# A change to a kernel

A Trainium2 kernel in raw Bass. Each change is traced through the code before it is run; then its result is given, and at the end why.

## The inputs

The reference program's inputs, by name, type and shape:

~~~text
L0_attn_x: float32 [8, 512, 128]
L0_attn_ln0_g: float32 [128]
L0_attn_ln0_b: float32 [128]
L0_attn_ln1_g: float32 [128]
L0_attn_ln1_b: float32 [128]
L0_attn_time_decay: float32 [128]
L0_attn_time_first: float32 [128]
L0_attn_tm_k: float32 [128]
L0_attn_tm_v: float32 [128]
L0_attn_tm_r: float32 [128]
L0_attn_Wk: float32 [128, 128]
L0_attn_Wv: float32 [128, 128]
L0_attn_Wr: float32 [128, 128]
L0_attn_Wo: float32 [128, 128]
L0_attn_cm_k: float32 [128]
L0_attn_cm_r: float32 [128]
L0_attn_Wck: float32 [128, 512]
L0_attn_Wcv: float32 [512, 128]
L0_attn_Wcr: float32 [128, 128]
L0_ffn_ln1_g: float32 [128]
L0_ffn_ln1_b: float32 [128]
L0_ffn_ln2_g: float32 [128]
L0_ffn_ln2_b: float32 [128]
L0_ffn_Wq: float32 [128, 128]
L0_ffn_Wk: float32 [128, 128]
L0_ffn_Wv: float32 [128, 128]
L0_ffn_Wo: float32 [128, 128]
L0_ffn_Wg: float32 [128, 8]
L0_ffn_W1: float32 [8, 128, 512]
L0_ffn_b1: float32 [8, 512]
L0_ffn_W2: float32 [8, 512, 128]
L0_ffn_b2: float32 [8, 128]
~~~

## The kernel

This version passes the check below. Parts that the changes do not touch are left out, as marked.

~~~python
from contextlib import ExitStack
import concourse.bass as bass
from concourse import mybir
F32 = mybir.dt.float32
F32R = mybir.dt.float32r
U32 = mybir.dt.uint32
ALU = mybir.AluOpType
ACT = mybir.ActivationFunctionType
AX_X = mybir.AxisListType.X
P = 128
EPS = 1e-5
VEC = ["L0_attn_ln0_g", "L0_attn_ln0_b", "L0_attn_ln1_g", "L0_attn_ln1_b", "L0_attn_time_decay",
       "L0_attn_time_first", "L0_attn_tm_k", "L0_attn_tm_v", "L0_attn_tm_r", "L0_attn_cm_k",
       "L0_attn_cm_r", "L0_ffn_ln1_g", "L0_ffn_ln1_b", "L0_ffn_ln2_g", "L0_ffn_ln2_b"]
SQUARE = ["L0_attn_Wk", "L0_attn_Wv", "L0_attn_Wr", "L0_attn_Wo", "L0_attn_Wcr",
# ... lines 16 to 18 left out
        self.sem, self.per, self.start = handle, per, start
    def at(self, b, k):
        return b * self.per + (k + self.start)
    def due(self, b, k):
        return not isinstance(b, int) or self.at(b, k) > self.start
class Chain:
    def __init__(self, engine, handle, per):
        self.engine, self.sem, self.per = engine, handle, per
    def begin(self, b, k=0):
        self.b, self.k = b, k
    def step(self, instruction):
        self.k += 1
        instruction.then_inc(self.sem, 1)
    def wait(self):
        self.engine.wait_ge(self.sem, self.b * self.per + self.k)
    def link(self, instruction):
        self.step(instruction)
        self.wait()
    def end(self):
        assert self.k == self.per, (self.sem, self.k, self.per)
def build(nc, t, out):
    x = t["L0_attn_x"]
    B, T, C = x.shape
# ... lines 42 to 44 left out
    E = t["L0_ffn_Wg"].shape[1]
    H, DH = 16, C // 16
    G = 4
    NG = H // G
# ... lines 49 to 53 left out
    assert C == P and T == 512 and E == 8 and NF == 4
    with ExitStack() as ctx:
        def sb(name, shape, dt=F32):
            return ctx.enter_context(nc.sbuf_tensor(name, shape, dt))
        def bank(name, shape):
            return ctx.enter_context(nc.psum_tensor(name, shape, F32))
        def sig(name, per=1, start=0):
            return Signal(ctx.enter_context(nc.semaphore(name)), per, start)
        def sem(name):
            return ctx.enter_context(nc.semaphore(name))
        sq = {n: sb(n, [P, C]) for n in SQUARE}
        wck = sb("wck", [P, F])
        wcv = sb("wcv", [P, NF, C])
        wg = sb("wg", [P, E])
        b2 = sb("b2", [E, C])
        w1h = sb("w1h", [P, E, F], F32R)
        w1l = sb("w1l", [P, E, F], F32R)
        w2 = sb("w2", [P, E, NF, C])
        NV = len(VEC)
        rows = sb("rows", [NV + E * NF, P])
# ... lines 74 to 79 stand in the diff
        idle_act = sb("idle_act", [P, 1])
        idle_dve = sb("idle_dve", [P, 1])
        wdec = sb("wdec", [P, 1])
        wrow = sb("wrow", [P, T])
        col = {n: cols[:, i:i + 1] for i, n in enumerate(VEC)}
        X = sb("X", [P, NT, C])
        Z0 = sb("Z0", [P, NT, C])
        ZA = sb("ZA", [P, NT, C])
        XA = sb("XA", [P, T + 1])
        D = sb("D", [P, T])
        MK = sb("MK", [P, T])
        MV = sb("MV", [P, T])
# ... lines 92 to 94 left out
        R = sb("R", [P, T])
        PP = sb("PP", [P, T + 1])
        EE = sb("EE", [P, 4, T])
        EV = sb("EV", [P, T])
        AA = sb("AA", [P, T + 1])
        BB = sb("BB", [P, T + 1])
        N2 = K
        D1 = D
        DD = EV
        N1 = EV
        GT = MV
        Y1 = sb("Y1", [P, NT, C])
        KK = EE
        RT = Z0
# ... lines 109 to 115 left out
        Q1 = sb("Q1", [P, NG, T], F32R)
# ... lines 117 to 138 left out
        w1 = H1[:, :, :, :].rearrange("p a f t -> p (a f t)").rearrange("p (e f) -> p e f", e=E)
# ... lines 140 to 142 left out
        EX = sb("EX", [P, NT, E])
        PR = sb("PR", [P, NT, E])
# ... lines 145 to 147 left out
        K0 = sb("K0", [P, NT, E])
        K1 = sb("K1", [P, NT, E])
        g1 = sb("g1", [P, NT])
        g2 = sb("g2", [P, NT])
        WT = sb("WT", [P, NT, E])
        WTT = CXT[0:E, :]
        psA = bank("psA", [P, T])
# ... lines 155 to 159 left out
        s_vec = sem("s_vec")
        s_sq = sem("s_sq")
        s_w1 = sem("s_w1")
        s_w2 = sem("s_w2")
        s_ident = sem("s_ident")
        s_const = sem("s_const")
        s_colT = sem("s_colT")
        s_cols = sem("s_cols")
# ... lines 168 to 174 stand in the diff
        def use(b, name):
            late, at = turns_late(name), USES.index(name)
            if not isinstance(b, int):
                before = use(3, name) - 3 * len(USES)
                return b * len(USES) + before
            own = b + late
            return sum(0 <= n - turns_late(u) < B and (n < own or i < at)
                       for n in range(-1, own + 1) for i, u in enumerate(USES))
        a_full = sem("a_full")
        a_taken = sem("a_taken")
# ... lines 185 to 189 left out
        hd_ready = sig("hd_ready")
        hmix_ready = sig("hmix_ready", 3)
        a_stats = sig("a_stats", 2)
        a_rstd = sig("a_rstd", 2)
        za_ready = sig("za_ready", 2)
        d_ready = sig("d_ready")
        mix_ready = sig("mix_ready", 2)
        args_ready = sig("args_ready")
# ... lines 198 to 205 stand in the diff
        NS = NG * NT * G
        s_full = sig("s_full", NS)
        s_taken = sig("s_taken", NS)
        t_full = sig("t_full", NS)
        t_taken = sig("t_taken", NS)
        m_ready = sig("m_ready", NG)
        v_full = sig("v_full", NG * NT)
        c_full = sig("c_full", NG)
        ct_ready = sig("ct_ready", NG)
        cx_ready = sig("cx_ready", NG)
        kept = sig("kept")
        X_CTX, X_OUT, X_ROWS, X_LOGITS, X_GATE, X_BIAS = range(6)
        x_full = sig("x_full", 6)
        x_taken = sig("x_taken", 6)
        h_full = sig("h_full", E * NF)
# ... lines 221 to 227 stand in the diff
            if s < 6:
                return []
            if s < 30:
                return [divmod(s - 6, NT)]
            return [(6, 2 * (s - 30)), (6, 2 * (s - 30) + 1)]
        c_stats = sig("c_stats")
        c_rstd = sig("c_rstd")
        zm_ready = sig("zm_ready")
# ... lines 236 to 239 left out
        dve_h, dve_a, dve_c = sem("dve_h"), sem("dve_a"), sem("dve_c")
        dve_m, dve_x = sem("dve_m"), sem("dve_x")
        pool_h, pool_a, pool_c = sem("pool_h"), sem("pool_a"), sem("pool_c")
# ... lines 243 to 248 left out
        def apart(engine):
            i = int(engine is nc.gpsimd)
            idle_turn[i] = (idle_turn[i] + 1) % 16
            unread = idle[:, i, idle_turn[i]:idle_turn[i] + 1]
            if engine is nc.gpsimd:
                engine.tensor_tensor(unread, half[:, 0:1], half[:, 0:1], ALU.mult)
            else:
                engine.tensor_copy(unread, half[:, 0:1])
# ... lines 257 to 267 left out
        def extras(s, *parts):
            for b, table in parts:
                if b is not None:
                    for step in table.get(s, ()):
                        step(b)
        block = ctx.enter_context(nc.Block())
        @block.sync
        def _(sp):
            for i, n in enumerate(VEC):
                sp.dma_start(rows[i:i + 1, :], t[n].rearrange("(a n) -> a n", a=1)).then_inc(s_vec, 16)
            sp.dma_start(rows[NV:NV + E * NF, :],
                         t["L0_ffn_b1"].rearrange("e (c p) -> (e c) p", p=P)).then_inc(s_vec, 16)
            def load(b):
                if x_used.due(b, 0):
                    sp.wait_ge(x_used.sem, x_used.at(b, 0))
                sp.dma_start(X[:, :, :], x[b].rearrange("(c p) n -> p c n", p=P)).then_inc(x_in.sem, 16)
            def store(b):
                sp.wait_ge(y_taken.sem, y_taken.at(b, E))
# ... lines 286 to 288 left out
            for n in SQUARE:
# ... lines 290 to 294 left out
            sp.dma_start(w1, t["L0_ffn_W1"].rearrange("e p f -> p e f")).then_inc(s_w1, 16)
            sp.dma_start(w2[:, :, :, :], t["L0_ffn_W2"].rearrange("e (c p) n -> p e c n", p=P)).then_inc(s_w2, 16)
            load(1)
            load(2)
            with sp.Fori(2, B - 1) as n:
                load(n + 1)
                store(n - 2)
# ... lines 302 to 308 stand in the diff
            pool.wait_ge(s_ident, 1)
# ... lines 310 to 315 stand in the diff
            pool.memset(PP[:, 0:1], NEG).then_inc(s_const, 1)
            pool.memset(AA[:, 0:1], 0.0).then_inc(s_const, 1)
            pool.memset(BB[:, 0:1], 0.0).then_inc(s_const, 1)
            pool.memset(QA[:, :, :, RS:HW], 0.0).then_inc(s_const, 1)
            pool.memset(KA[:, :, :, RM:HW], 0.0).then_inc(s_const, 1)
            pool.memset(KA[:, :, :, RS:RM], 1.0).then_inc(s_const, 1)
            pool.memset(VA[:, :, :, DH + 1:HW], 0.0).then_inc(s_const, 1)
# ... lines 323 to 329 stand in the diff
                own.link(pool.tensor_scalar(rs[:, 1, :], var, EPS, None, ALU.add))
                last = pool.tensor_tensor(rs[:, 0, :], rs[:, 1, :], half[:, :], ALU.pow)
                if not both:
                    return last
                own.link(last)
                own.link(pool.tensor_tensor(rs[:, 1, :], rs[:, 0, :], rs[:, 0, :], ALU.mult))
                own.step(pool.tensor_tensor(rs[:, 1, :], rs[:, 1, :], var, ALU.mult))
                own.wait()
                apart(pool)
                own.link(pool.tensor_scalar(rs[:, 1, :], rs[:, 1, :], EPS, None, ALU.add))
                own.link(pool.tensor_tensor(rs[:, 2, :], rs[:, 1, :], half[:, :], ALU.pow))
                return pool.tensor_tensor(rs[:, 3, :], rs[:, 2, :], rs[:, 0, :], ALU.mult)
# ... lines 342 to 344 left out
            def head_norm(b):
                own_h.begin(b)
                pool.wait_ge(h_stats.sem, h_stats.at(b, 1))
                apart(pool)
                rstd(own_h, mvH, rsH, True).then_inc(h_rstd.sem, 1)
                own_h.end()
            def head_shift(b):
                shift(b, "ZA").then_inc(hd_ready.sem, 1)
            def head_sigmoid(b):
                pool.wait_ge(a_taken, use(b, "R") + 1)
                apart(pool)
                pool.tensor_scalar(R[:, :], R[:, :], 0.5, 0.5, ALU.mult, ALU.add).then_inc(r_ready.sem, 1)
# ... lines 357 to 364 stand in the diff
            def tail_shift(b):
                shift(b, "xc").then_inc(d_ready.sem, 1)
            def square(b):
                for f in range(NF):
                    pool.wait_ge(a_taken, use(b, f"kk{f}") + 1)
                    pool.tensor_tensor(KK[:, f, :], KK[:, f, :], KK[:, f, :], ALU.mult).then_inc(kk_ready.sem, 1)
            def norm_2(b):
                pool.wait_ge(a_stats.sem, a_stats.at(b, 2))
                apart(pool)
                rstd(own_a, mvA, rsA, True).then_inc(a_rstd.sem, 1)
                own_a.end()
            def copy_k(b):
                pool.wait_ge(hi_ready.sem, hi_ready.at(b, 1))
                apart(pool)
                pool.tensor_copy(KA[:, :, :, 2 * DH:RS], KA[:, :, :, 0:DH]).then_inc(hi_copied.sem, 1)
            def copy_q(b):
                pool.wait_ge(hi_ready.sem, hi_ready.at(b, 2))
                apart(pool)
                pool.tensor_copy(QA[:, :, :, DH:2 * DH], QA[:, :, :, 0:DH]).then_inc(hi_copied.sem, 1)
            def keep(b):
# ... lines 385 to 387 left out
                pool.tensor_tensor(XZ[:, :, :], X1[:, :, :], Z1[:, :, :], ALU.add)
                pool.tensor_scalar(Z1b[:, :, :], Z1[:, :, :], 1.0, None, ALU.mult).then_inc(kept.sem, 1)
            def c_norm(b):
                own_c.begin(b)
                pool.wait_ge(c_stats.sem, c_stats.at(b, 1))
                apart(pool)
                rstd(own_c, mvC, rsC, False).then_inc(c_rstd.sem, 1)
                own_c.end()
# ... lines 396 to 408 stand in the diff
            act.wait_ge(s_colT, 1)
            act.activation(cols[:, :], psA[:, 0:NV + E * NF], ACT.Copy).then_inc(s_cols, 1)
            act.wait_ge(s_cols, 1)
            act.activation(wdec[:, :], col["L0_attn_time_decay"], ACT.Exp).then_inc(s_dec, 1)
            act.wait_ge(s_const, N_CONST)
            act.activation(idle_act[:, :], half[:, 0:1], ACT.Copy).then_inc(h_taken.sem, 1)
            def affine(dst, src, g, c):
                return act.activation(dst, src, ACT.Identity, bias=col[c], scale=col[g])
            def head_rows(b):
                act.wait_ge(a_full, use(b, "ZA") + 1)
                affine(XA[:, 1:T + 1], psA[:, :], "L0_attn_ln0_g", "L0_attn_ln0_b").then_inc(a_taken, 1)
            def head_k(b):
                act.wait_ge(a_full, use(b, "K") + 1)
                act.activation(K[:, :], psA[:, :], ACT.Copy).then_inc(a_taken, 1)
            def head_v(b):
                act.wait_ge(a_full, use(b, "V") + 1)
                act.activation(V[:, :], psA[:, :], ACT.Copy).then_inc(a_taken, 1)
            def head_r(b):
                act.wait_ge(a_full, use(b, "R") + 1)
                act.activation(R[:, :], psA[:, :], ACT.Tanh, scale=0.5).then_inc(a_taken, 1)
            def wkv_exps(b):
                act.wait_ge(args_ready.sem, args_ready.at(b, 1))
                act.activation(EE[:, :, :], EE[:, :, :], ACT.Exp).then_inc(exps_ready.sem, 1)
            def rows_1(b):
                act.wait_ge(a_full, use(b, "xc") + 1)
                affine(XA[:, 1:T + 1], psA[:, :], "L0_attn_ln1_g", "L0_attn_ln1_b").then_inc(a_taken, 1)
            def relu(f):
                def step(b):
                    act.wait_ge(a_full, use(b, f"kk{f}") + 1)
                    act.activation(KK[:, f, :], psA[:, :], ACT.Relu).then_inc(a_taken, 1)
                return step
            def receptance(b):
                act.wait_ge(a_full, use(b, "rr") + 1)
                act.activation(RT[:, :, :], tokens(psA[:, :]), ACT.Tanh, scale=0.5).then_inc(a_taken, 1)
            def rows_2(b):
                act.wait_ge(a_full, use(b, "zh") + 1)
                affine(HT[:, :], psA[:, :], "L0_ffn_ln1_g", "L0_ffn_ln1_b").then_inc(a_taken, 1)
            def take_kt(g):
                def step(b):
# ... lines 448 to 453 stand in the diff
                act.wait_ge(a_full, use(b, "v") + 1)
                act.activation(VA[:, :, :, 0:DH], heads(psA[:, :]), ACT.Copy).then_inc(a_taken, 1)
            def q2(b, g):
                act.wait_ge(a_full, use(b, f"q2_{g}") + 1)
                act.activation(Q2[:, g % 2, :], psA[:, :], ACT.Copy).then_inc(a_taken, 1)
            def exps(b, g, c, j):
                n = g * NT * G + c * G + j
# ... lines 461 to 465 left out
            def c_ctx(b):
                act.wait_ge(x_full.sem, x_full.at(b, X_CTX + 1))
                act.activation(CXT[:, :], psX[:, :], ACT.Copy).then_inc(x_taken.sem, 1)
            def c_norm(b):
# ... lines 470 to 472 left out
            def c_gate(b):
                act.wait_ge(x_taken.sem, x_taken.at(b, X_LOGITS + 1))
                act.activation(EX[:, :, :], EX[:, :, :], ACT.Exp).then_inc(ex_ready.sem, 1)
            def c_gate_t(b):
                act.wait_ge(x_full.sem, x_full.at(b, X_GATE + 1))
                act.activation(WTT, psX[0:E, :], ACT.Copy).then_inc(x_taken.sem, 1)
            def gelu(b, e, f):
                if e >= 2 and f == 0:
                    act.wait_ge(y_full.sem, y_full.at(b, e - 1))
                act.wait_ge(h_full.sem, h_full.at(b, e * NF + f + 1))
# ... lines 483 to 490 stand in the diff
                    g, k = divmod(s, PER)
                    for i in range(2):
                        extras(s + i / 2, (post, POST), (head, HEAD), (tail, TAIL))
                        if k < NT and core is not None:
                            exps(core, g, k, 2 * i)
                            exps(core, g, k, 2 * i + 1)
                        if k >= NT and post is not None:
                            gelu(post, 2 * g + (k - NT) // 2, (k - NT) % 2 * 2 + i)
                        if k == 5 and i == 0:
                            nxt = core if g + 1 < NG else tail
                            if nxt is not None:
                                q2(nxt, (g + 1) % NG)
                if core is not None:
                    c_ctx(core)
            over(act, turn)
        @block.tensor
        def _(pe):
            pe.wait_ge(s_ident, 2)
            pe.wait_ge(s_vec, N_VEC)
            pe.transpose(psA[:, 0:NV + E * NF], rows[:, :], ident[0:NV + E * NF, 0:NV + E * NF]).then_inc(s_colT, 1)
            pe.wait_ge(s_cols, 1)
            pe.wait_ge(s_const, N_CONST)
            pe.wait_ge(s_sq, N_SQ)
# ... lines 514 to 521 left out
            def head_rows(b):
                pe.wait_ge(zh_ready.sem, zh_ready.at(b, 1))
                if not isinstance(b, int) or b > 0:
                    pe.wait_ge(a_taken, use(b, "ZA"))
                transposes(psA, ZA).then_inc(a_full, 1)
            def head_k(b):
                pe.wait_ge(hmix_ready.sem, hmix_ready.at(b, 1))
                pe.wait_ge(a_taken, use(b, "K"))
                pe.matmul(psA[:, :], sq["L0_attn_Wk"][:, :], MK[:, :], start=True, stop=True).then_inc(a_full, 1)
            def head_v(b):
                pe.wait_ge(hmix_ready.sem, hmix_ready.at(b, 2))
                pe.wait_ge(a_taken, use(b, "V"))
                pe.matmul(psA[:, :], sq["L0_attn_Wv"][:, :], MV[:, :], start=True, stop=True).then_inc(a_full, 1)
            def head_r(b):
                pe.wait_ge(hmix_ready.sem, hmix_ready.at(b, 3))
                pe.wait_ge(a_taken, use(b, "R"))
                pe.matmul(psA[:, :], sq["L0_attn_Wr"][:, :], MR[:, :], start=True, stop=True).then_inc(a_full, 1)
            def time_mix_out(b):
                pe.wait_ge(g_ready.sem, g_ready.at(b, 1))
                pe.wait_ge(a_taken, use(b, "wo"))
                to_tokens(psA, GT, sq["L0_attn_Wo"][:, :]).then_inc(a_full, 1)
            def rows_1(b):
                pe.wait_ge(za_ready.sem, za_ready.at(b, 1))
                pe.wait_ge(a_taken, use(b, "xc"))
                transposes(psA, ZA).then_inc(a_full, 1)
            def channel_mix_in(f):
                def step(b):
                    if f == 0:
                        pe.wait_ge(mix_ready.sem, mix_ready.at(b, 1))
                    pe.wait_ge(a_taken, use(b, f"kk{f}"))
                    pe.matmul(psA[:, :], chunk(wck, f), MK[:, :], start=True, stop=True).then_inc(a_full, 1)
                return step
            def receptance(b):
                pe.wait_ge(mix_ready.sem, mix_ready.at(b, 2))
                pe.wait_ge(a_taken, use(b, "rr"))
                to_tokens(psA, MR, sq["L0_attn_Wcr"][:, :]).then_inc(a_full, 1)
            def channel_mix_out():
                for c in range(NT):
                    for f in range(NF):
                        last = pe.matmul(chunk(psA, c), chunk(KK[:, f, :], c), wcv[:, f, :],
                                         start=(f == 0), stop=(f == NF - 1))
                return last
            def channel_mix(b):
                pe.wait_ge(kk_ready.sem, kk_ready.at(b, NF))
                pe.wait_ge(a_taken, use(b, "kv"))
                channel_mix_out().then_inc(a_full, 1)
            def rows_2(b):
                pe.wait_ge(za_ready.sem, za_ready.at(b, 2))
                pe.wait_ge(a_taken, use(b, "zh"))
                transposes(psA, ZA).then_inc(a_full, 1)
            def project_k(b):
                pe.wait_ge(a_taken, use(b, "zh") + 1)
                pe.wait_ge(a_taken, use(b, "k"))
                to_tokens(psA, HT, sq["L0_ffn_Wk"][:, :]).then_inc(a_full, 1)
            def project_q(b):
                pe.wait_ge(a_taken, use(b, "q"))
                to_tokens(psA, HT, sq["L0_ffn_Wq"][:, :]).then_inc(a_full, 1)
            def project_v(b):
                pe.wait_ge(a_taken, use(b, "v"))
                to_tokens(psA, HT, sq["L0_ffn_Wv"][:, :]).then_inc(a_full, 1)
            def turn_k(g):
                def step(b):
                    pe.wait_ge(hi_copied.sem, hi_copied.at(b, 1))
                    pe.wait_ge(a_taken, use(b, f"kt{g}"))
                    transposes(psA, KA[:, :, g * G:(g + 1) * G, :].rearrange("p c h w -> p c (h w)")).then_inc(a_full, 1)
                return step
            def turn_q(g):
                def step(b):
                    pe.wait_ge(hi_copied.sem, hi_copied.at(b, 2))
                    pe.wait_ge(a_taken, use(b, f"qt{g}"))
                    transposes(psA, QA[:, :, g * G:(g + 1) * G, :].rearrange("p c h w -> p c (h w)")).then_inc(a_full, 1)
                return step
            def score(b, g, u):
                c, j = divmod(u, G)
                n = g * NT * G + u
                if u == 0:
                    pe.wait_ge(a_taken, use(b, f"qt{g}") + 1)
# ... lines 599 to 601 left out
                pe.matmul(psS[:, n % 2, :], chunk(Q1[r, g, :], c), KT[r, g, :],
                          start=True, stop=True).then_inc(s_full.sem, 1)
            def q2(b, g):
                pe.wait_ge(m_ready.sem, m_ready.at(b, g + 1))
                pe.wait_ge(a_taken, use(b, f"q2_{g}"))
                transposes(psA, QA[:, :, g * G:(g + 1) * G, :].rearrange("p c h w -> p c (h w)")).then_inc(a_full, 1)
            def score_t(b, post, g, c, j):
                n = g * NT * G + c * G + j
                if c == 0 and j == 0:
                    pe.wait_ge(a_taken, use(b, f"q2_{g}") + 1)
                    if post is not None and h_taken.due(post, 2 * NF * g):
                        pe.wait_ge(h_taken.sem, h_taken.at(post, 2 * NF * g))
# ... lines 614 to 633 left out
            def c_ctx(b):
# ... lines 635 to 641 left out
            def c_norm(b):
# ... lines 643 to 645 left out
            def c_logits(b):
                pe.wait_ge(x_taken.sem, x_taken.at(b, X_LOGITS))
                for c in range(NT):
                    last = pe.matmul(psX[:, c * E:(c + 1) * E], chunk(MT, c), wg[:, :], start=True, stop=True)
                last.then_inc(x_full.sem, 1)
            def c_gate(b):
                pe.wait_ge(wt_ready.sem, wt_ready.at(b, 1))
                pe.wait_ge(x_taken.sem, x_taken.at(b, X_GATE))
                for c in range(NT):
                    last = pe.transpose(chunk(psX[0:E, :], c), WT[:, c, :], ident[:, :])
                last.then_inc(x_full.sem, 1)
            def c_bias(b):
                pe.wait_ge(x_taken.sem, x_taken.at(b, X_BIAS))
                to_tokens(psX, WTT, b2[:, :]).then_inc(x_full.sem, 1)
            def hidden(b, core, e, f):
# ... lines 661 to 663 left out
                if n % (2 * NF) == 0 and core is not None:
                    pe.wait_ge(t_taken.sem, t_taken.at(core, (n // (2 * NF) + 1) * NT * G))
# ... lines 666 to 673 left out
                pe.matmul(bank, w1h[:, e, w], ML[:, :], start=False, stop=True).then_inc(h_full.sem, 1)
            def expert(b, e, c, f):
                if c == 0 and f == 0:
                    pe.wait_ge(s_w2, 16)
                    pe.wait_ge(h_taken.sem, h_taken.at(b, (e + 1) * NF))
                    pe.wait_ge(y_taken.sem, y_taken.at(b, e))
                last = pe.matmul(chunk(psY, c), chunk(H1[:, e % 2, f, :], c), w2[:, e, f, :],
                                 start=(f == 0), stop=(f == NF - 1))
# ... lines 682 to 690 stand in the diff
                for s in slots:
                    g, k = divmod(s, PER)
                    nxt = core if g + 1 < NG else tail
                    tiles = score_tiles(k) if nxt is not None else ()
                    chunks = expert_chunks(s) if post is not None else ()
                    early = [(e, c) for e, c in chunks if c == NT - 1 or s == SLOTS - 1]
                    late = [(e, c) for e, c in chunks if c == 0 or s == SLOTS - 2]
                    mid = [(e, c) for e, c in chunks if (e, c) not in early + late]
                    for e, c in early:
                        for f in range(NF):
                            expert(post, e, c, f)
                    extras(s, (post, POST), (head, HEAD), (tail, TAIL))
                    if k < NT:
                        for j in range(G):
                            if core is not None:
                                score_t(core, post, g, k, j)
                            if j >= G - len(tiles):
                                score(nxt, (g + 1) % NG, tiles[j - G + len(tiles)])
                            for e, c in mid:
                                expert(post, e, c, j)
                            if k and j == 1 and core is not None:
                                times_v(core, g, k - 1)
                            if j == 1:
                                extras(s + 0.5, (post, POST), (head, HEAD), (tail, TAIL))
                    else:
                        if k == NT and core is not None:
                            times_v(core, g, NT - 1)
                        if k == 5 and nxt is not None:
                            q2(nxt, (g + 1) % NG)
                        if post is not None:
                            hidden(post, core, 2 * g + (k - NT) // 2, (k - NT) % 2 * 2)
                        for u in tiles:
                            score(nxt, (g + 1) % NG, u)
                        for e, c in mid:
                            for f in range(NF):
                                expert(post, e, c, f)
                        extras(s + 0.5, (post, POST), (head, HEAD), (tail, TAIL))
                        if post is not None:
                            hidden(post, core, 2 * g + (k - NT) // 2, (k - NT) % 2 * 2 + 1)
                        if k == 5 and core is not None:
                            context(core, g)
                    for e, c in late:
                        for f in range(NF):
                            expert(post, e, c, f)
                if core is not None:
                    c_ctx(core)
                if post is not None:
                    for c in range(NT):
                        for f in range(NF):
                            expert(post, E - 1, c, f)
            over(pe, turn)
# ... lines 742 to 748 stand in the diff
            dve.wait_ge(s_dec, 1)
            dve.tensor_scalar(wdec[:, :], wdec[:, :], -1.0, None, ALU.mult).then_inc(s_wrow, 1)
            dve.memset(wrow[:, :], 0.0).then_inc(s_wrow, 1)
            dve.wait_ge(s_wrow, 2)
            dve.tensor_scalar(wrow[:, :], wrow[:, :], wdec[:, 0:1], None, ALU.add).then_inc(s_wrow, 1)
            dve.wait_ge(s_wrow, 3)
            dve.wait_ge(s_const, N_CONST)
            dve.tensor_copy(idle_dve[:, :], half[:, 0:1]).then_inc(y_taken.sem, 1)
# ... lines 757 to 761 left out
            def stats(own, src, st, mv):
                for c in range(NT):
                    last = dve.bn_stats(st[:, c, :], src[:, c, :])
                own.step(last)
                own.wait()
                apart(dve)
# ... lines 768 to 770 left out
            def normed(dst, src, mv, rs):
                for c in range(NT):
                    last = dve.tensor_scalar(dst[:, c, :], src[:, c, :], mv[:, c, 0:1], rs[:, c:c + 1],
                                             ALU.subtract, ALU.mult)
                return last
            def mix(dst, name):
                return dve.scalar_tensor_tensor(out=dst[:, :], in0=D[:, :], scalar=col[name], in1=XA[:, 0:T],
                                                op0=ALU.mult, op1=ALU.add)
            def head_stats(b):
                own_h.begin(b)
                dve.wait_ge(x_in.sem, x_in.at(b, 16))
                stats(own_h, X, stH, mvH).then_inc(h_stats.sem, 1)
            def head_norm(b):
                dve.wait_ge(h_rstd.sem, h_rstd.at(b, 1))
                normed(ZA, X, mvH, rsH[:, 3, :]).then_inc(zh_ready.sem, 1)
                normed(Z0, X, mvH, rsH[:, 0, :])
            def head_mixes(b):
# ... lines 788 to 790 left out
            def wkv_args(b):
                dve.wait_ge(a_taken, use(b, "K") + 1)
                own_h.link(dve.tensor_tensor_scan(PP[:, 1:T + 1], wrow[:, :], K[:, :], NEG, ALU.add, ALU.max))
                dve.scalar_tensor_tensor(out=EE[:, 0, :], in0=PP[:, 0:T], scalar=wdec[:, 0:1], in1=PP[:, 1:T + 1],
                                         op0=ALU.add, op1=ALU.subtract)
                dve.tensor_tensor(EE[:, 1, :], K[:, :], PP[:, 1:T + 1], ALU.subtract)
                own_h.link(dve.scalar_tensor_tensor(out=DD[:, :], in0=K[:, :], scalar=col["L0_attn_time_first"],
                                                    in1=PP[:, 0:T], op0=ALU.add, op1=ALU.subtract))
                dve.tensor_scalar(EE[:, 2, :], DD[:, :], 0.0, -1.0, ALU.max, ALU.mult)
                dve.tensor_scalar(EE[:, 3, :], DD[:, :], 0.0, None, ALU.min).then_inc(args_ready.sem, 1)
                own_h.end()
            def wkv_scans(b):
# ... lines 803 to 821 stand in the diff
                dve.wait_ge(a_taken, use(b, "wo") + 1)
                stats(own_a, Y1, stA, mvA).then_inc(a_stats.sem, 1)
            def norm_1(b):
                dve.wait_ge(a_rstd.sem, a_rstd.at(b, 1))
                normed(ZA, Y1, mvA, rsA[:, 0, :]).then_inc(za_ready.sem, 1)
            def mixes(b):
                dve.wait_ge(d_ready.sem, d_ready.at(b, 1))
# ... lines 829 to 839 stand in the diff
                dve.tensor_tensor(X1[:, :, :], RT[:, :, :], Y1[:, :, :], ALU.add).then_inc(x_used.sem, 1)
                dve.wait_ge(x_used.sem, x_used.at(b, 1))
                stats(own_a, X1, stA, mvA).then_inc(a_stats.sem, 1)
                own_a.end()
            def norm_2(b):
                dve.wait_ge(a_rstd.sem, a_rstd.at(b, 2))
                normed(ZA, X1, mvA, rsA[:, 3, :]).then_inc(za_ready.sem, 1)
                normed(Z1, X1, mvA, rsA[:, 0, :]).then_inc(z1_ready.sem, 1)
            def split_k(b):
                dve.wait_ge(a_full, use(b, "k") + 1)
                dve.tensor_copy(KA[:, :, :, 0:DH].bitcast(F32R), heads(psA[:, :])).then_inc(hi_ready.sem, 1)
                dve.wait_ge(hi_ready.sem, hi_ready.at(b, 1))
                dve.tensor_tensor(KA[:, :, :, DH:2 * DH], heads(psA[:, :]), KA[:, :, :, 0:DH],
                                  ALU.subtract).then_inc(a_taken, 1)
            def split_q(b):
                dve.wait_ge(a_full, use(b, "q") + 1)
                dve.tensor_copy(QA[:, :, :, 0:DH].bitcast(F32R), heads(psA[:, :])).then_inc(hi_ready.sem, 1)
# ... lines 857 to 867 stand in the diff
                dve.wait_ge(s_full.sem, s_full.at(b, n + 1))
                dve.tensor_reduce(NM[:, c, g * G + j:g * G + j + 1], psS[:, n % 2, :], AX_X, ALU.max,
                                  negate=True).then_inc(s_taken.sem, 1)
            def maxima_beside_q(b, g):
                own_m.begin(b, g)
                dve.wait_ge(s_taken.sem, s_taken.at(b, (g + 1) * NT * G))
                hs = slice(g * G, (g + 1) * G)
                own_m.link(dve.tensor_copy(QA[:, :, hs, RS].bitcast(F32R), NM[:, :, hs]))
# ... lines 876 to 880 left out
            def context(b, g):
                dve.wait_ge(c_full.sem, c_full.at(b, g + 1))
                if g == 0:
                    own_x.begin(b)
# ... lines 885 to 887 left out
                own_x.link(dve.reciprocal(RD[:, :, :], ctx4[:, :, :, DH]))
                dve.tensor_tensor(CX[:, :, g * G:(g + 1) * G, :], ctx4[:, :, :, 0:DH],
                                  RD[:, :, :].unsqueeze(3).to_broadcast([P, NT, G, DH]), ALU.mult).then_inc(cx_ready.sem, 1)
                if g == NG - 1:
                    own_x.end()
            def c_ctx(b):
                own_c.begin(b)
                dve.wait_ge(kept.sem, kept.at(b, 1))
                dve.wait_ge(x_full.sem, x_full.at(b, X_OUT + 1))
                dve.tensor_tensor(XZ[:, :, :], tokens(psX[:, :]), XZ[:, :, :], ALU.add)
                dve.tensor_tensor(Y3[:, :, :], tokens(psX[:, :]), Z1b[:, :, :], ALU.add).then_inc(x_taken.sem, 1)
                dve.wait_ge(x_taken.sem, x_taken.at(b, X_OUT + 1))
                stats(own_c, Y3, stC, mvC).then_inc(c_stats.sem, 1)
            def c_norm(b):
                dve.wait_ge(c_rstd.sem, c_rstd.at(b, 1))
                normed(ZM, Y3, mvC, rsC[:, 0, :]).then_inc(zm_ready.sem, 1)
            def bc(v):
                return v.unsqueeze(2).to_broadcast([P, NT, E])
            def c_gate(b):
                dve.wait_ge(x_full.sem, x_full.at(b, X_LOGITS + 1))
                logits = psX[:, 0:NT * E].rearrange("p (c e) -> p c e", e=E)
                own_c.link(dve.tensor_reduce(g1[:, :], logits, AX_X, ALU.max))
                dve.tensor_tensor(EX[:, :, :], logits, bc(g1[:, :]), ALU.subtract).then_inc(x_taken.sem, 1)
            def c_top(b):
                dve.wait_ge(ex_ready.sem, ex_ready.at(b, 1))
                own_c.link(dve.tensor_reduce(g1[:, :], EX[:, :, :], AX_X, ALU.add))
                own_c.link(dve.reciprocal(g2[:, :], g1[:, :]))
                own_c.step(dve.tensor_tensor(PR[:, :, :], EX[:, :, :], bc(g2[:, :]), ALU.mult))
                own_c.wait()
                apart(dve)
                for c in range(NT):
                    last = dve.max(M8[:, c, :], PR[:, c, :])
                own_c.step(last)
                own_c.wait()
                apart(dve)
                for c in range(NT):
                    last = dve.max_index(I8[:, c, :], M8[:, c, :], PR[:, c, :])
                own_c.link(last)
                own_c.link(dve.tensor_copy(IF[:, :, :], I8[:, :, 0:2]))
                experts = iota[:, :].unsqueeze(1).to_broadcast([P, NT, E])
                dve.tensor_tensor(K0[:, :, :], experts, bc(IF[:, :, 0]), ALU.is_equal)
                own_c.link(dve.tensor_tensor(K1[:, :, :], experts, bc(IF[:, :, 1]), ALU.is_equal))
                own_c.link(dve.tensor_tensor(K0[:, :, :], K0[:, :, :], K1[:, :, :], ALU.add))
                own_c.link(dve.tensor_tensor(K1[:, :, :], PR[:, :, :], K0[:, :, :], ALU.mult))
                own_c.link(dve.tensor_reduce(g1[:, :], K1[:, :, :], AX_X, ALU.add))
                own_c.link(dve.reciprocal(g2[:, :], g1[:, :]))
                dve.tensor_tensor(WT[:, :, :], K1[:, :, :], bc(g2[:, :]), ALU.mult).then_inc(wt_ready.sem, 1)
            def c_bias(b):
                dve.wait_ge(x_full.sem, x_full.at(b, X_BIAS + 1))
                dve.wait_ge(out_done.sem, out_done.at(b, 0))
                dve.tensor_tensor(RES[:, :, :], tokens(psX[:, :]), XZ[:, :, :], ALU.add).then_inc(x_taken.sem, 1)
            def add_expert(b, e):
                dve.wait_ge(y_full.sem, y_full.at(b, e + 1))
                if e == 0:
                    dve.wait_ge(x_taken.sem, x_taken.at(b, X_BIAS + 1))
                else:
                    dve.wait_ge(y_taken.sem, y_taken.at(b, e))
                for c in range(NT):
                    last = dve.scalar_tensor_tensor(out=RES[:, c, :], in0=chunk(psY, c), scalar=WT[:, c, e:e + 1],
                                                    in1=RES[:, c, :], op0=ALU.mult, op1=ALU.add)
# ... lines 948 to 957 stand in the diff
                    nxt = core if g + 1 < NG else tail
                    tiles = score_tiles(k) if nxt is not None else ()
                    if k == 5 and core is not None:
                        context_t(core, g)
                    extras(s, (post, POST), (tail, TAIL), (head, HEAD))
                    for u in tiles[:len(tiles) // 2]:
                        maximum(nxt, (g + 1) % NG, u)
                    if k < NT:
                        extras(s + 0.5, (post, POST), (tail, TAIL), (head, HEAD))
# ... lines 967 to 970 left out
                    if k == 6 and core is not None:
                        context(core, g)
                    if k >= NT:
                        extras(s + 0.5, (post, POST), (tail, TAIL), (head, HEAD))
                    if post is not None:
                        for e, c in expert_chunks(s):
                            if c == NT - 1:
                                add_expert(post, e)
                if post is not None:
                    add_expert(post, E - 1)
                if isinstance(tail, int) and tail == 0:
                    split_w1()
            over(dve, turn)
_INS = VEC + SQUARE + ["L0_attn_x", "L0_attn_Wck", "L0_attn_Wcv", "L0_ffn_Wg", "L0_ffn_W1", "L0_ffn_b1",
# ... lines 985 to 1001 left out
~~~

## The check

Each version is built for the chip and then run in the instruction-level simulator with its race detector on. The run must end, and the outputs must be finite and agree with the reference within bounds. A version can fail by a data race, a semaphore race, a deadlock, NaN or inf, wrong values, a read of memory that it has not written, or a refusal by the build. The simulator fills memory that was never written with NaN and refuses most reads of bytes that still belong to an earlier tile.

## Change 1, to the kernel above

~~~diff
--- before.py
+++ after.py
@@ -74,6 +74,7 @@
         cols = sb("cols", [P, NV + E * NF])
         ident = sb("ident", [P, P])
         half = sb("half", [P, NT])
+        neg1 = sb("neg1", [P, 1])
         iota = sb("iota", [P, E])
         idle = sb("idle", [P, 2, 16])
         idle_turn = [0, 0]
@@ -168,7 +169,7 @@
         s_dec = sem("s_dec")
         s_wrow = sem("s_wrow")
         s_w1s = sem("s_w1s")
-        USES = ["q2_1", "wo", "xc", "kk0", "q2_2", "kk1", "kk2", "kk3", "rr", "kv", "zh", "k", "kt0", "q2_3", "q", "ZA",
+        USES = ["q2_1", "wo", "xc", "kk0", "q2_2", "kk1", "kk2", "kk3", "rr", "kv", "zh", "k", "q2_3", "kt0", "q", "ZA",
                 "qt0", "K", "V", "R", "kt1", "qt1", "q2_0", "v", "kt2", "qt2", "kt3", "qt3"]
         def turns_late(u):
             return -1 if u.isupper() else int(u in ("q2_1", "q2_2", "q2_3"))
@@ -198,8 +199,12 @@
         exps_ready = sig("exps_ready")
         r_ready = sig("r_ready")
         n2_ready = sig("n2_ready")
+        bb_ready = sig("bb_ready")
+        d1_ready = sig("d1_ready")
         g_ready = sig("g_ready")
         kk_ready = sig("kk_ready", NF)
+        y1x_ready = sig("y1x_ready")
+        rt_ready = sig("rt_ready")
         z1_ready = sig("z1_ready")
         hi_ready = sig("hi_ready", 2)
         hi_copied = sig("hi_copied", 2)
@@ -221,7 +226,7 @@
         h_taken = sig("h_taken", E * NF, start=1)
         y_full = sig("y_full", E)
         y_taken = sig("y_taken", E, start=1)
-        SCORES = (2, 3, 4, 4, 3, 0, 0, 0)
+        SCORES = (0, 4, 4, 4, 4, 0, 0, 0)
         def score_tiles(k):
             return range(sum(SCORES[:k]), sum(SCORES[:k + 1]))
         def expert_chunks(s):
@@ -302,7 +307,7 @@
             for b in range(B - 3, B):
                 store(b)
             sp.wait_ge(out_done.sem, out_done.at(B - 1, 16))
-        N_VEC, N_SQ, N_CONST = 16 * (NV + 1), 16 * (len(SQUARE) + 4), 10 + E
+        N_VEC, N_SQ, N_CONST = 16 * (NV + 1), 16 * (len(SQUARE) + 4), 11 + E
         @block.gpsimd
         def _(pool):
             pool.memset(ident[:, :], 0.0).then_inc(s_ident, 1)
@@ -310,6 +315,7 @@
             pool.affine_select(out=ident[:, :], in_=ident[:, :], compare_op=ALU.not_equal, fill=1.0, base=0,
                                pattern=[[-1, P]], channel_multiplier=1).then_inc(s_ident, 1)
             pool.memset(half[:, :], -0.5).then_inc(s_const, 1)
+            pool.memset(neg1[:, :], -1.0).then_inc(s_const, 1)
             for e in range(E):
                 pool.memset(iota[:, e:e + 1], float(e)).then_inc(s_const, 1)
             pool.memset(XA[:, 0:1], 0.0).then_inc(s_const, 1)
@@ -323,7 +329,7 @@
             pool.memset(VA[:, :, :, DH:DH + 1], 1.0).then_inc(s_const, 1)
             pool.wait_ge(s_const, N_CONST)
             own_h = Chain(pool, pool_h, 6)
-            own_a = Chain(pool, pool_a, 7)
+            own_a = Chain(pool, pool_a, 9)
             own_c = Chain(pool, pool_c, 1)
             def rstd(own, mv, rs, both):
                 var = mv[:, :, 1]
@@ -357,8 +363,20 @@
             def side(b):
                 pool.wait_ge(exps_ready.sem, exps_ready.at(b, 1))
                 pool.tensor_tensor(N2[:, :], EE[:, 3, :], V[:, :], ALU.mult).then_inc(n2_ready.sem, 1)
+            def wkv_out(b):
+                own_a.begin(b)
+                pool.wait_ge(bb_ready.sem, bb_ready.at(b, 1))
+                own_a.link(pool.tensor_tensor(D1[:, :], EE[:, 2, :], BB[:, 0:T], ALU.mult))
+                own_a.link(pool.tensor_tensor(D1[:, :], D1[:, :], EE[:, 3, :], ALU.add))
+                pool.tensor_tensor(D1[:, :], D1[:, :], neg1[:, :].to_broadcast([P, T]), ALU.pow).then_inc(d1_ready.sem, 1)
+            def residual(b):
+                pool.wait_ge(za_ready.sem, za_ready.at(b, 1))
+                pool.tensor_tensor(Y1[:, :, :], Y1[:, :, :], X[:, :, :], ALU.add).then_inc(y1x_ready.sem, 1)
+            def sigmoid(b):
+                pool.wait_ge(a_taken, use(b, "rr") + 1)
+                apart(pool)
+                pool.tensor_scalar(RT[:, :, :], RT[:, :, :], 0.5, 0.5, ALU.mult, ALU.add).then_inc(rt_ready.sem, 1)
             def norm_1(b):
-                own_a.begin(b)
                 pool.wait_ge(a_stats.sem, a_stats.at(b, 1))
                 apart(pool)
                 rstd(own_a, mvA, rsA, False).then_inc(a_rstd.sem, 1)
@@ -396,13 +414,15 @@
             def c_split(b):
                 pool.wait_ge(x_taken.sem, x_taken.at(b, X_ROWS + 1))
                 pool.tensor_tensor(ML[:, :], MT[:, :], MH[:, :].bitcast(F32), ALU.subtract).then_inc(ml_ready.sem, 1)
-            HEAD = {20: (head_norm,), 24: (head_shift,), 27: (head_sigmoid,)}
-            TAIL = {4: (side,), 8: (norm_1,), 10: (tail_shift,), 13: (square,), 17: (norm_2,), 20: (copy_k,), 22: (copy_q,)}
+            HEAD = {21: (head_norm,), 24.5: (head_shift,), 27.5: (head_sigmoid,)}
+            TAIL = {4: (side,), 5: (wkv_out,), 9: (norm_1,), 11: (tail_shift,), 12: (residual,), 13: (square,), 15.5: (sigmoid,), 17: (norm_2,),
+                    21: (copy_k,), 22: (copy_q,)}
             CORE = {12: (keep,)}
             POST = {0: (c_norm,), 3: (c_split,)}
             def turn(tail, head, core, post, slots=range(SLOTS)):
                 for s in slots:
                     extras(s, (post, POST), (core, CORE), (tail, TAIL), (head, HEAD))
+                    extras(s + 0.5, (post, POST), (core, CORE), (tail, TAIL), (head, HEAD))
             over(pool, turn)
         @block.scalar
         def _(act):
@@ -448,6 +468,11 @@
                     act.wait_ge(a_full, use(b, f"kt{g}") + 1)
                     act.activation(KT[:, g, :], psA[:, :], ACT.Copy).then_inc(a_taken, 1)
                 return step
+            def take_qt(g):
+                def step(b):
+                    act.wait_ge(a_full, use(b, f"qt{g}") + 1)
+                    act.activation(Q1[:, g, :], psA[:, :], ACT.Copy).then_inc(a_taken, 1)
+                return step
             def take_v(b):
                 if v_full.due(b, 0):
                     act.wait_ge(v_full.sem, v_full.at(b, 0))
@@ -483,8 +508,9 @@
                 act.activation(H1[:, e % 2, f, :], psT[:, f % 2, :], ACT.Gelu_apprx_tanh,
                                bias=cols[:, NV + e * NF + f:NV + e * NF + f + 1]).then_inc(h_taken.sem, 1)
             HEAD = {23.5: (head_rows,), 26: (head_k,), 26.5: (head_v,), 27: (head_r,)}
-            TAIL = {0: (wkv_exps,), 10: (rows_1,), 12.5: (relu(0),), 13.5: (relu(1),), 14: (relu(2),), 14.5: (relu(3),), 15: (receptance,),
-                    19: (rows_2,), 20.5: (take_kt(0),), 28: (take_kt(1),), 29.5: (take_v,), 30: (take_kt(2),), 31: (take_kt(3),)}
+            TAIL = {0: (wkv_exps,), 10.5: (rows_1,), 12.5: (relu(0),), 13.5: (relu(1),), 14: (relu(2),), 14.5: (relu(3),), 15: (receptance,),
+                    19: (rows_2,), 21.5: (take_kt(0),), 24: (take_qt(0),), 28: (take_kt(1),), 29: (take_qt(1),), 29.5: (take_v,),
+                    30: (take_kt(2),), 30.5: (take_qt(2),), 31: (take_kt(3),), 31.5: (take_qt(3),)}
             POST = {2: (c_norm,), 4: (c_gate,), 8: (c_gate_t,)}
             def turn(tail, head, core, post, slots=range(SLOTS)):
                 for s in slots:
@@ -682,9 +708,9 @@
                 if c == NT - 1 and f == NF - 1:
                     last.then_inc(y_full.sem, 1)
             HEAD = {23.5: (head_rows,), 26: (head_k,), 26.5: (head_v,), 27: (head_r,)}
-            TAIL = {7: (time_mix_out,), 10: (rows_1,), 12.5: (channel_mix_in(0),), 13.5: (channel_mix_in(1),),
+            TAIL = {8: (time_mix_out,), 10.5: (rows_1,), 12.5: (channel_mix_in(0),), 13.5: (channel_mix_in(1),),
                     14: (channel_mix_in(2),), 14.5: (channel_mix_in(3),), 15: (receptance,), 16: (channel_mix,), 19: (rows_2,),
-                    20: (project_k,), 20.5: (turn_k(0),), 22: (project_q,), 24: (turn_q(0),), 28: (turn_k(1),), 29: (turn_q(1),),
+                    20.5: (project_k,), 21.5: (turn_k(0),), 22: (project_q,), 24: (turn_q(0),), 28: (turn_k(1),), 29: (turn_q(1),),
                     29.5: (project_v,), 30: (turn_k(2),), 30.5: (turn_q(2),), 31: (turn_k(3),), 31.5: (turn_q(3),)}
             POST = {0: (c_out,), 2: (c_norm,), 3: (c_logits,), 8: (c_gate,), 9: (c_bias,)}
             def turn(tail, head, core, post, slots=range(SLOTS)):
@@ -742,7 +768,7 @@
         @block.vector
         def _(dve):
             own_h = Chain(dve, dve_h, 3)
-            own_a = Chain(dve, dve_a, 11)
+            own_a = Chain(dve, dve_a, 7)
             own_m = Chain(dve, dve_m, NG)
             own_x = Chain(dve, dve_x, NG)
             own_c = Chain(dve, dve_c, 13)
@@ -803,19 +829,17 @@
                 own_a.begin(b)
                 dve.wait_ge(exps_ready.sem, exps_ready.at(b, 1))
                 dve.wait_ge(a_taken, use(b, "V") + 1)
+                dve.tensor_tensor_scan(BB[:, 1:T + 1], EE[:, 0, :], EE[:, 1, :], 0.0, ALU.mult, ALU.add).then_inc(bb_ready.sem, 1)
                 own_a.link(dve.tensor_tensor(EV[:, :], EE[:, 1, :], V[:, :], ALU.mult))
-                dve.tensor_tensor_scan(BB[:, 1:T + 1], EE[:, 0, :], EE[:, 1, :], 0.0, ALU.mult, ALU.add)
                 own_a.link(dve.tensor_tensor_scan(AA[:, 1:T + 1], EE[:, 0, :], EV[:, :], 0.0, ALU.mult, ALU.add))
             def wkv_out(b):
-                dve.tensor_tensor(N1[:, :], EE[:, 2, :], AA[:, 0:T], ALU.mult)
-                own_a.link(dve.tensor_tensor(D1[:, :], EE[:, 2, :], BB[:, 0:T], ALU.mult))
-                own_a.link(dve.tensor_tensor(D1[:, :], D1[:, :], EE[:, 3, :], ALU.add))
-                own_a.link(dve.reciprocal(D1[:, :], D1[:, :]))
+                own_a.link(dve.tensor_tensor(N1[:, :], EE[:, 2, :], AA[:, 0:T], ALU.mult))
                 dve.wait_ge(n2_ready.sem, n2_ready.at(b, 1))
                 own_a.link(dve.tensor_tensor(N1[:, :], N1[:, :], N2[:, :], ALU.add))
-                own_a.link(dve.tensor_tensor(N1[:, :], N1[:, :], D1[:, :], ALU.mult))
                 dve.wait_ge(r_ready.sem, r_ready.at(b, 1))
-                dve.tensor_tensor(GT[:, :], N1[:, :], R[:, :], ALU.mult).then_inc(g_ready.sem, 1)
+                own_a.link(dve.tensor_tensor(N1[:, :], N1[:, :], R[:, :], ALU.mult))
+                dve.wait_ge(d1_ready.sem, d1_ready.at(b, 1))
+                dve.tensor_tensor(GT[:, :], N1[:, :], D1[:, :], ALU.mult).then_inc(g_ready.sem, 1)
             def stats_1(b):
                 dve.wait_ge(a_full, use(b, "wo") + 1)
                 dve.tensor_tensor(Y1[:, :, :], tokens(psA[:, :]), Z0[:, :, :], ALU.add).then_inc(a_taken, 1)
@@ -829,11 +853,10 @@
                 for m, n in ((MK, "L0_attn_cm_k"), (MR, "L0_attn_cm_r")):
                     mix(m, n).then_inc(mix_ready.sem, 1)
             def stats_2(b):
-                dve.wait_ge(a_taken, use(b, "rr") + 1)
-                own_a.link(dve.tensor_scalar(RT[:, :, :], RT[:, :, :], 0.5, 0.5, ALU.mult, ALU.add))
+                dve.wait_ge(rt_ready.sem, rt_ready.at(b, 1))
                 dve.wait_ge(a_full, use(b, "kv") + 1)
                 dve.tensor_tensor(RT[:, :, :], tokens(psA[:, :]), RT[:, :, :], ALU.mult).then_inc(a_taken, 1)
-                own_a.link(dve.tensor_tensor(Y1[:, :, :], Y1[:, :, :], X[:, :, :], ALU.add))
+                dve.wait_ge(y1x_ready.sem, y1x_ready.at(b, 1))
                 dve.wait_ge(a_taken, use(b, "kv") + 1)
                 if kept.due(b, 0):
                     dve.wait_ge(kept.sem, kept.at(b, 0))
@@ -857,11 +880,6 @@
                 dve.wait_ge(hi_ready.sem, hi_ready.at(b, 2))
                 dve.tensor_tensor(QA[:, :, :, 2 * DH:RS], heads(psA[:, :]), QA[:, :, :, 0:DH],
                                   ALU.subtract).then_inc(a_taken, 1)
-            def take_qt(g):
-                def step(b):
-                    dve.wait_ge(a_full, use(b, f"qt{g}") + 1)
-                    dve.tensor_copy(Q1[:, g, :], psA[:, :]).then_inc(a_taken, 1)
-                return step
             def maximum(b, g, u):
                 c, j = divmod(u, G)
                 n = g * NT * G + u
@@ -948,10 +966,10 @@
                 last.then_inc(y_taken.sem, 1)
                 if e == E - 1:
                     own_c.end()
-            HEAD = {20.5: (head_stats,), 23: (head_norm,), 25: (head_mixes,), 28.5: (wkv_args,)}
-            TAIL = {4.5: (wkv_scans,), 5: (wkv_out,), 8: (stats_1,), 9: (norm_1,), 12.5: (mixes,), 17: (stats_2,), 18: (norm_2,),
-                    20.5: (split_k,), 22: (split_q,), 24: (take_qt(0),), 29: (take_qt(1),), 30.5: (take_qt(2),), 31.5: (take_qt(3),)}
-            POST = {0: (c_ctx,), 1.5: (c_norm,), 3: (c_gate,), 4.5: (c_top,), 9: (c_bias,)}
+            HEAD = {21: (head_stats,), 23: (head_norm,), 25: (head_mixes,), 28.5: (wkv_args,)}
+            TAIL = {5: (wkv_scans,), 6: (wkv_out,), 8.5: (stats_1,), 9.5: (norm_1,), 12.5: (mixes,), 16.5: (stats_2,), 18: (norm_2,),
+                    20.5: (split_k,), 22: (split_q,)}
+            POST = {0: (c_ctx,), 1.5: (c_norm,), 3: (c_gate,), 6.5: (c_top,), 9: (c_bias,)}
             def turn(tail, head, core, post, slots=range(SLOTS)):
                 for s in slots:
                     g, k = divmod(s, PER)
~~~

### Trace

1. The hunks, in diff order.
 - SBUF: adds `neg1` [P,1].
 - `USES`: swaps `kt0` and `q2_3`.
 - Signals: adds `bb_ready`, `d1_ready`, `y1x_ready`, `rt_ready`.
 - `SCORES`: (2,3,4,4,3,0,0,0) becomes (0,4,4,4,4,0,0,0), over the two psS banks.
 - `N_CONST`: 10+E to 11+E, with a memset of `neg1`.
 - Pool: `own_a` 7 to 9. New `wkv_out` (D1=D, EE, BB), `residual` (Y1, X) and `sigmoid` (RT=Z0). `begin` moves, slots move, half slots added.
 - ACT: gains `take_qt` (psA to Q1) and moves slots.
 - PE: moves slots.
 - DVE: `own_a` 11 to 7. `wkv_scans` is reordered, `wkv_out` and `stats_2` are thinned, `take_qt` goes, slots move; `c_top` goes from 4.5 to 6.5.

2. Constants. The increments of `s_const` are half, XA, PP, AA, BB, QA, two KA and two VA, which is 10, plus E for iota. With `neg1` that is 11+E, equal to `N_CONST`. Pool itself waits for `N_CONST` before its steps, so `neg1` is written before the pow reads it. `neg1` itself holds 4 bytes per partition; the SBUF total cannot be formed.

3. psA order. PER is 8, since four groups fill 32 slots. PE issues: q2_1 at 5, wo 8, xc 10.5, kk0 12.5, q2_2 at 13, kk1 13.5, kk2 14, kk3 14.5, rr 15, kv 16, zh 19, k 20.5, q2_3 at 21, kt0 21.5, q 22, ZA 23.5, qt0 24, K 26, V 26.5, R 27, kt1 28, qt1 29 (extras come before q2), q2_0 at 29, v 29.5, then kt2, qt2, kt3, qt3. This is the new `USES` exactly. Without the swap, kt0 at 21.5 would have disagreed.
 ACT takes in the same order: q2_1, xc 10.5, kk0 12.5, q2_2 at 13 with i=0, kk1 to kk3, rr, zh 19, q2_3 at 21 with i=0, kt0 21.5, ZA, qt0 24, K, V, R, kt1, qt1 29, q2_0, v, kt2, qt2 30.5, kt3, qt3 31.5. DVE takes wo 8.5, kv 16.5, k 20.5, q 22. Each PE use waits `a_taken` for the one before, so increments of `a_taken` from two engines never overlap.

4. Chain counts. Pool: `wkv_out` 2 links, `rstd(..., False)` 1, `rstd(..., True)` 6 (link, link, link, step, link, link). Total 9; `begin` now sits in the first of the three. DVE: scans 2, `wkv_out` 3, stats 1, stats 1, giving 7. The old sum 2+5+1+2+1 = 11 confirms one step per `stats`. Both `end` asserts hold.

5. Pool `wkv_out`. Can D1, which is D, still be in use by the head mixes? Pool's earlier `head_sigmoid(b)` waited `use(b, "R") + 1`, which follows `head_r` and its wait for all three `hmix_ready`; the three reads of D are done. BB comes from the scan carrying `bb_ready`; EE was seen through `exps_ready` in `side`. BB column 0 is the Pool memset. D1's two writes are linked before each next read. The divisor is positive: where DD is not negative, exp(min(DD,0)) is 1; where DD is negative, exp(-max(DD,0)) is 1 and BB is at least 1, since PP is the running maximum and so one of EE 0 and EE 1 is 1 at each step of the scan; so pow -1 is finite. Pool already runs ALU.pow with an SBUF operand, and the broadcast is a step-0 free dimension; no PSUM is touched, which the Trainium skill's PSUM page forbids for GpSimd.
 Next writer of D is `tail_shift`, behind xc, `za_ready`, wo and `g_ready`, hence after GT read D1. EE is overwritten by `relu` later still.

6. DVE `wkv_scans` and `wkv_out`. EV is linked before the AA scan, and AA is linked before N1 (the same buffer as EV) is rewritten. The N1 multiplies are each linked; N2, R and D1 have waits on `n2_ready`, `r_ready`, `d1_ready`. BB of b+1 is written only after DVE passed `d1_ready` of b. Closed.

7. `residual`. Does it overwrite Y1 while `norm_1` reads? It waits `za_ready.at(b, 1)`, carried by the last of four `normed` instructions; the VectorE queue is strict FIFO by the Trainium skill's PSUM page, and the increment is on completion. X: the DVE X1 add waits `y1x_ready` and then increments `x_used`, so the reload of X follows Pool's read. The X1 read of RT keeps the wait on `use(b, "kv") + 1`.

8. `sigmoid`. RT is written by ACT `receptance` with the rr increment that Pool waits on; DVE waits `rt_ready` before multiplying. Z0 is rewritten in `head_norm` on DVE at 23, after 16.5. Closed by `dve.wait_ge(rt_ready.sem, rt_ready.at(b, 1))`.

9. ACT `take_qt`. DVE used to have seen `s_full`; ACT has not. Can it overwrite Q1 under a `score` of the previous batch? Scores of core groups 1 to 3 end at slot 20 and group 0 at 28 of the turn before, all earlier on PE than qt0 at 24. The Trainium skill's TensorE page states that matmuls start and complete in program order, so `a_full` of the transpose covers them. `score` waits `use(b, f"qt{g}") + 1` at u=0, now at slot 25 for group 0. Copying PSUM to SBUF is legal for ACT.

10. `SCORES` and deadlock. The sum is 16 = NT*G. At k=1 to 3 the index j-4+4 runs 0 to 3; at k=0 there are none. With two psS banks tile u needs the maximum of u-2. DVE takes tiles 0 and 1 before extras(s+0.5), and PE issues them before its own extras(s+0.5). Slot 9: DVE c_bias needs PE's extras(9), issued before the scores; then `norm_1` at 9.5 needs Pool 9, which needs DVE 8.5, already run. Slot 12: PE scores precede 12.5, where `channel_mix_in(0)` needs DVE `mixes`. The rest of the DVE maxima are in left-out lines before the k>=NT extras; the old schedule too ended at k=4. Slot 18: `norm_2` needs Pool 17, which needs DVE 16.5. Slot 25: `head_mixes` needs Pool 24.5, which needs ACT 23.5. No cycle.

11. Other moves. Pool 5 needs DVE 5; DVE 6 needs Pool 5; PE 8 needs DVE 6; DVE 8.5 needs PE 8. `c_top` at 6.5 precedes PE `c_gate` at 8 and the first `add_expert` at 9; ex_ready comes from ACT 4. Its chain order in `own_c` is unchanged. Pool 21 runs `copy_k`, then `head_norm`, after DVE 20.5 and 21. The fractional Pool slots are reached by the new extras(s + 0.5).

12. QA. The read by q2_3 of the core at 21 comes before `project_q` at 22 on PE, whose `a_full` gates `split_q`. So the QA rewrite is behind the read.

13. Weighing. No fault is found. The riskiest new access is ACT writing Q1 without an `s_full` wait; it is closed by `act.wait_ge(a_full, use(b, f"qt{g}") + 1)` with TensorE completion order. The remaining doubt is in left-out lines around the DVE maxima. The forecast is that the version passes.

Verdict before the run: it passes the check (chance of passing: 87 in 100).

### Result

The version passed the check.

## Why change 1 passed

A near version deadlocked:

~~~text
DeadlockException: Deadlock detected!
simulate(): machine quiescent with 38 timeline(s) still parked — deadlock:
  core 0 I-167: parked on SemWait { wait: SyncWait { sync_type: semaphore, id: 126, ant_name: Some("exps_ready"), wait_mode: sem_ge_imm, wait_value: Some(1), wait_reg: None }, receive_overhead_ns: 35 }
  core 0 I-1956: parked on SemWait { wait: SyncWait { sync_type: semaphore, id: 119, ant_name: Some("hmix_ready"), wait_mode: sem_ge_imm, wait_value: Some(1), wait_reg: None }, receive_overhead_ns: 12 }
[cut]
~~~

From that version to this one:

~~~diff
--- before.py
+++ after.py
@@ -423,4 +423,5 @@
                 for s in slots:
                     extras(s, (post, POST), (core, CORE), (tail, TAIL), (head, HEAD))
+                    extras(s + 0.5, (post, POST), (core, CORE), (tail, TAIL), (head, HEAD))
             over(pool, turn)
         @block.scalar
~~~

The weakest place is the Pool step table. The change puts three Pool steps at half slots, two moved and one new: `24.5: (head_shift,)`, `27.5: (head_sigmoid,)` and `15.5: (sigmoid,)`. `extras` runs a step only where `table.get(s, ())` finds the exact key, and the Pool loop formerly called it with whole `s` only. The added `extras(s + 0.5, (post, POST), (core, CORE), (tail, TAIL), (head, HEAD))` reaches those keys.

The near version lacks only that line, so the three steps are never emitted. No `head_shift` means no increment of `hd_ready`. `head_mixes` most likely waits there (its body is left out), so `hmix_ready` stays at 0. The message shows a wait for `hmix_ready` at 1, likely `head_k(0)` on the tensor queue. Without K, `wkv_args` gives no `args_ready`, ACT gives no `exps_ready`, and the wait for `exps_ready` at 1 is likely Pool's `side(0)`. `r_ready` and `rt_ready` would also lack their producers.

In the old kernel the two head steps stood at keys 24 and 27, and DVE scaled RT itself, so whole slots sufficed. The deciding rule comes from the code: a step whose key no loop passes is silently dropped. With the line present, these three steps run, and the chain counts (Pool 9, DVE 7) and the `USES` order match the code.

The trace in hindsight. The forecast was right. Step 11 decided it with "The fractional Pool slots are reached by the new extras(s + 0.5)", and step 10 named the dependency the near version breaks: `head_mixes` needs Pool 24.5. Step 13 ranked ACT's write of Q1 as riskiest; the near version instead broke at the Pool half slots. Step 10 rested on left-out lines for the later DVE maxima, and its account of `head_mixes` waiting on Pool rests on a body that is left out. The pass settles the deadlock doubt for the simulator; nothing was run on a chip.

To carry over. When steps in a slot table move to fractional keys, check that the loop of that same engine looks up those keys: an exact-match `get` drops an unreached step without an error, and its semaphore is never incremented.
